# A change to a kernel

A Trainium2 kernel in raw Bass. Each change is traced through the code before it is run; then its result is given, and at the end why.

## The inputs

From the reference program:

~~~python
kernel_name = 'mk_gnn_resnorm_d4_gnn_r32_2a44a5'
~~~

The reference program's inputs, by name, type and shape:

~~~text
x: float32 [3125, 128]
src: int32 [53125]
dst: int32 [53125]
edge_type_8: int32 [53125]
L0_gnn_message_W: float32 [8, 128, 128]
L0_gnn_message_b: float32 [8, 128]
L0_gnn_gru_w_ih: float32 [384, 128]
L0_gnn_gru_w_hh: float32 [384, 128]
L0_gnn_gru_b_ih: float32 [384]
L0_gnn_gru_b_hh: float32 [384]
L1_gnn_W1: float32 [128, 128]
L1_gnn_b1: float32 [128]
L1_gnn_W2: float32 [128, 128]
L1_gnn_b2: float32 [128]
L1_gnn_c1_Wl: float32 [128, 128]
L1_gnn_c1_bl: float32 [128]
L1_gnn_c1_Wr: float32 [128, 128]
L1_gnn_c2_Wl: float32 [128, 128]
L1_gnn_c2_bl: float32 [128]
L1_gnn_c2_Wr: float32 [128, 128]
L2_gnn_weight: float32 [8, 128, 128]
L2_gnn_self_loop_weight: float32 [128, 128]
L2_gnn_bias: float32 [128]
L3_gnn_W: float32 [128, 128]
L3_gnn_att: float32 [4, 64]
L3_gnn_bias: float32 [128]
~~~

## The kernel

This version passes the check below. Parts that the changes do not touch are left out, as marked.

~~~python
import concourse.bass as bass
from concourse import mybir
from concourse.alu_op_type import AluOpType as ALU
from contextlib import ExitStack
F32 = mybir.dt.float32
BF16 = mybir.dt.bfloat16
I32 = mybir.dt.int32
ACT = mybir.ActivationFunctionType
AX = mybir.AxisListType
ds = bass.ds
P = 128
NODES, EDGES, FEAT, TYPES = 3125, 53125, 128, 8
HEADS, HEAD_F = 4, 32
TILES = -(-NODES // P)
PADN = TILES * P
FULL = NODES // P
LASTN = NODES - FULL * P
HALVES = 2
UNIT = HALVES * P
PADE = -(-EDGES // UNIT) * UNIT
PER = PADE // P
LASTP = EDGES - (P - 1) * PER
P_BITS, TYPE_BITS = P.bit_length() - 1, TYPES.bit_length() - 1
SLOTS = 8
GROUP = 5
GROUPS = TILES // GROUP
GW = GROUP * P
AW = 132
TROW = FEAT + HEADS + 6
FAR = 2.0 ** 100
EPS = 1e-5
LAG_TURN, LAG_MASK, LAG_MAX, LAG_SPREAD, LAG_LOGIT, LAG_EXP, LAG_WEIGHT, LAG_SUM, LAG_ADD = 1, 2, 3, 4, 4, 5, 5, 6, 7
LAG_LAST = 7
LEAD = 2
class Cut:
    def __init__(self, halves, uj, skew):
        self.halves, self.edges, self.skew = halves, halves * P, skew
        self.bits = self.edges.bit_length() - 1
        self.rows = PADE // self.edges
        self.units = self.rows + TILES - 1
        self.turns = self.units // SLOTS
        self.uj, self.uq = uj, self.units // uj
        assert self.uq * uj == self.units and self.uq <= P and self.turns * SLOTS == self.units
CHUNKS = Cut(1, 4, 0)
PAIRS = Cut(HALVES, 2, LAG_MAX)
assert GROUPS * GROUP == TILES and 0 < LASTP <= PER
class Unit:
    def __init__(self, cut, turn, at):
        self.cut = cut
        self.n = turn * SLOTS + at
        self.at = at
        self.slot = at % SLOTS
        self.round = turn + at // SLOTS
    def count(self, more=0, k=0):
        return self.n + (1 + more + k * CHUNKS.units)
    def gathered(self, k):
        return self.round * (16 * self.cut.halves) + (self.cut.halves + k * CHUNKS.turns) * 16
    def within(self):
        return not isinstance(self.n, int) or 0 <= self.n < self.cut.units
    def loads(self):
        return not isinstance(self.n, int) or -self.cut.skew <= self.n < self.cut.units
    def after(self, n):
        return not isinstance(self.n, int) or self.n >= n
def over_units(eng, cut, step, lag):
    for b in range(SLOTS):
        step(lambda delay: Unit(cut, 0, b - delay))
    with eng.Fori(1, cut.turns) as turn:
        for b in range(SLOTS):
            step(lambda delay: Unit(cut, turn, b - delay))
    for b in range(lag):
        step(lambda delay: Unit(cut, cut.turns, b - delay))
def build(nc, x, src, dst, etype, L0W, L0b, w_ih, w_hh, b_ih, b_hh, W1, b1, W2, b2, c1l, c1b, c1r,
          c2l, c2b, c2r, L2W, L2S, L2b, L3W, L3a, L3b, out):
    with ExitStack() as ctx:
        def sb(name, shape, dt=F32):
            return ctx.enter_context(nc.sbuf_tensor(name, shape, dt))
        def sem(name):
            return ctx.enter_context(nc.semaphore(name))
        typed_table = nc.dram_tensor("typed_table", (PADN * TYPES, FEAT), F32, kind="Internal").ap()
        node_table = nc.dram_tensor("node_table", (PADN, FEAT), F32, kind="Internal").ap()
        gat_table = nc.dram_tensor("gat_table", (PADN, TROW), F32, kind="Internal").ap()
        list_code = nc.dram_tensor("list_code", (PADE, 1), I32, kind="Internal").ap()
        list_dst = nc.dram_tensor("list_dst", (PADE, 1), I32, kind="Internal").ap()
        unit_tiles = {cut: nc.dram_tensor(f"unit_tiles{cut.halves}", (cut.units, 1), I32, kind="Internal").ap() for cut in (CHUNKS, PAIRS)}
        PS = ctx.enter_context(nc.psum_tensor("PS", [P, 8 * 512], F32))
# ... lines 86 to 133 left out
        def of_cut(name, shape, dt=F32):
            return {cut: sb(f"{name}{cut.halves}", shape(cut), dt) for cut in (CHUNKS, PAIRS)}
        pr = of_cut("pr", lambda c: [c.uq, 3, c.uj])
        prc = of_cut("prc", lambda c: [c.uq, c.uj, TILES])
# ... lines 138 to 146 left out
        tile_at = of_cut("tile_at", lambda c: [1, c.units + 4], I32)
        ix = sb("ix", [P, SLOTS, HALVES], I32)
        g = sb("g", [P, SLOTS, HALVES, TROW])
        oh = sb("oh", [P, SLOTS, HALVES, P])
        ohm = sb("ohm", [P, SLOTS, HALVES, P], BF16)
        ohT = sb("ohT", [P, SLOTS, HALVES, P], BF16)
        aT = sb("aT", [12, SLOTS, HALVES, P], BF16)
        cm = sb("cm", [P, SLOTS, 12])
        lg = sb("lg", [P, SLOTS, 3, HALVES, HEADS])
        bm = sb("bm", [P, SLOTS, 8])
        bmp = sb("bmp", [P, SLOTS, 3, 8], BF16)
        bmr = sb("bmr", [P, SLOTS, 8])
        zero8 = sb("zero8", [P, 8])
        fs = sb("fs", [P, SLOTS, HALVES, 8])
        state = sb("state", [P, TILES + 1, 8])
        wd = sb("wd", [P, SLOTS, HALVES, HEADS])
        dm = sb("dm", [P, SLOTS, HEADS])
        rescale = sb("rescale", [P, SLOTS, HEADS])
        wm = sb("wm", [P, SLOTS, HALVES, HEADS, HEAD_F + 1])
        stats = sb("stats", [P, GROUP, 6])
        mv = sb("mv", [P, GROUP, 2])
# ... lines 168 to 214 left out
        split_ready = sem("split_ready")
        spread, logits, weights, weighted = sem("spread"), sem("logits"), sem("weights"), sem("weighted")
        out_rows, out_written = sem("out_rows"), sem("out_written")
        block = ctx.enter_context(nc.Block())
# ... lines 219 to 221 left out
        def region(r, width=GW):
            return PS[:, 1024 * r:1024 * r + width]
        def bank(b, n=512, p=P):
            return PS[0:p, 512 * b:512 * b + n]
        def acc_cols(tile, n):
            return acc[:, ds(tile * AW, n)]
        @block.sync
        def _(sp):
# ... lines 230 to 239 left out
            def typed(k):
                with sp.Fori(0, GROUPS) as i:
                    for j in range(GROUP):
                        sp.wait_ge(typed_evac[k], i * (2 * GROUP) + 2 * j + 2)
                        sp.dma_start(typed_table[ds(i * (GW * TYPES) + j * P * TYPES, P * TYPES), :].rearrange("(p t) d -> p (t d)", t=TYPES),
                                     typed_out[:, j, :]).then_inc(typed_written[k][j], 16)
            def plain(k):
                with sp.Fori(0, GROUPS) as i:
                    sp.wait_ge(rows_ready[k], i + 1)
                    sp.dma_start(node_table[ds(i * GW, GW), :].rearrange("(j p) d -> p j d", p=P),
                                 rows[:, ds(i * GW, GW)].rearrange("p (j d) -> p j d", d=FEAT)).then_inc(table_written[k + 1], 16)
# ... lines 251 to 267 left out
        def _(pool):
            steps = [0]
            def link(ins):
                steps[0] += 1
                ins.then_inc(pool_seq, 1)
                pool.wait_ge(pool_seq, steps[0])
# ... lines 274 to 307 left out
            with pool.If(disorder > 0):
                pool.wait_ge(place_ready, 1)
                with pool.Fori(0, PER) as t:
                    pool.tensor_copy(scat[:, 0:1], e_pos[:, ds(t, 1)])
                    pool.tensor_copy(scat[:, 1:2], e_code[:, ds(t, 1)])
                    pool.tensor_copy(scat[:, 2:3], e_dst[:, ds(t, 1)]).then_inc(place_ready, 1)
                    pool.wait_ge(place_ready, t + 2)
                    pool.sem_inc(pace, 1)
                    pool.indirect_dma_start(list_code, bass.IndirectOffsetOnAxis(ap=scat[:, 0:1], axis=0),
                                            scat[:, 1:2], None).then_inc(scattered, 16)
                    pool.indirect_dma_start(list_dst, bass.IndirectOffsetOnAxis(ap=scat[:, 0:1], axis=0),
                                            scat[:, 2:3], None).then_inc(scattered, 16)
                    pool.wait_ge(scattered, t * 32 + 32)
                    pool.sem_inc(pace, 1)
            with pool.Else():
                pool.dma_start(list_code.rearrange("(p t) a -> p (t a)", t=PER), e_code[:, :]).then_inc(scattered, 16)
                pool.dma_start(list_dst.rearrange("(p t) a -> p (t a)", t=PER), e_dst[:, :]).then_inc(scattered, 16)
                pool.wait_ge(scattered, 32)
                pool.sem_inc(pace, 1)
            for at, cut in enumerate((CHUNKS, PAIRS)):
                pool.wait_ge(units_ready, at + 1)
                pool.sem_inc(pace, 1)
                code_rows = list_code.rearrange("(r e) a -> r (e a)", e=cut.edges)
                dst_rows = list_dst.rearrange("(r e) a -> r (e a)", e=cut.edges)
                for j in range(cut.uj):
                    where = bass.IndirectOffsetOnAxis(ap=unit_row[cut][:, j:j + 1], axis=0)
                    pool.indirect_dma_start(got_i[cut][:, j, :], None, code_rows, where).then_inc(rows_got[cut], 16)
                    pool.indirect_dma_start(got_i[cut][:, cut.uj + j, :], None, dst_rows, where).then_inc(rows_got[cut], 16)
                pool.dma_start(unit_tiles[cut].rearrange("(j p) a -> p (j a)", p=cut.uq), unit_tile[cut][:, :],
                               allow_slow_non_contiguous=True).then_inc(unit_dma, 16)
            pool.wait_ge(unit_dma, 32)
            for cut in (CHUNKS, PAIRS):
                pool.dma_start(tile_at[cut][:, cut.skew:cut.skew + cut.units], unit_tiles[cut].rearrange("n a -> a n")).then_inc(tiles_loaded, 16)
            split_step = sem("split_step")
            def split(u):
                if not u.within():
                    return
                whole, left = bm[:, u.slot, :], bmr[:, u.slot, :]
                part = [bmp[:, u.slot, n, :] for n in range(3)]
                pool.wait_ge(seg_max, u.count())
                pool.tensor_tensor(part[0], whole, zero8[:, :], ALU.add).then_inc(split_step, 1)
                pool.wait_ge(split_step, u.n * 3 + 1)
                pool.tensor_tensor(left, whole, part[0], ALU.subtract).then_inc(split_step, 1)
                pool.wait_ge(split_step, u.n * 3 + 2)
                pool.tensor_tensor(part[1], left, zero8[:, :], ALU.add).then_inc(split_step, 1)
                pool.wait_ge(split_step, u.n * 3 + 3)
                pool.tensor_tensor(part[2], left, part[1], ALU.subtract).then_inc(split_ready, 1)
            def gathers(k, cut, table, width, written, total):
                for s in written:
                    pool.wait_ge(s, total)
                def gather(u):
                    pool.wait_ge(ix_ready, u.count(0, k))
                    pool.sem_inc(pace, 1)
                    for half in range(cut.halves):
                        pool.indirect_dma_start(g[:, u.slot, half, 0:width], None, table,
                                                bass.IndirectOffsetOnAxis(ap=ix[:, u.slot, half:half + 1], axis=0))\
                            .then_inc(arrived[u.slot], 16)
                def beat(at):
                    u = at(0)
                    if u.within():
                        gather(u)
                    if k == 4:
                        split(at(LEAD + LAG_MAX))
                over_units(pool, cut, beat, LEAD + LAG_MAX if k == 4 else 0)
            gathers(0, CHUNKS, typed_table, FEAT, typed_written[0], 16 * GROUPS)
            gathers(1, CHUNKS, node_table, FEAT, [table_written[1]], 16 * GROUPS)
            gathers(2, CHUNKS, node_table, FEAT, [table_written[2]], 16 * GROUPS)
            gathers(3, CHUNKS, typed_table, FEAT, typed_written[1], 16 * GROUPS)
            gathers(4, PAIRS, gat_table, TROW, [table_written[4]], 16)
        @block.scalar
        def _(act):
            for n, w in ((W1i, W1), (W2i, W2), (C1L, c1l), (C1R, c1r), (C2L, c2l), (C2R, c2r), (L3i, L3W)):
                act.dma_start(wraw[:, n, :], w).then_inc(loaded_w, 16)
            for n, w in ((IH, w_ih), (HH, w_hh)):
                act.dma_start(wraw[:, n:n + 3, :], w.rearrange("(k p) d -> p k d", p=P)).then_inc(loaded_w, 16)
            act.dma_start(L0W_sb[:, :, :], L0W.rearrange("t h d -> h t d")).then_inc(loaded_w, 16)
            act.dma_start(L2W_sb[:, :, :], L2W.rearrange("t h d -> h t d")).then_inc(loaded_w, 16)
            act.dma_start(selfw[:, :], L2S).then_inc(loaded_w, 16)
            act.dma_start(L0b_raw[:, 0, :], L0b.rearrange("t d -> (t d)").partition_broadcast(96)).then_inc(loaded_w, 16)
            act.dma_start(L3b_bc[:, :], L3b.partition_broadcast(P)).then_inc(loaded_w, 16)
            for n, b in ((B_IH, b_ih), (B_HH, b_hh)):
                act.dma_start(bcol[:, n:n + 3], b.rearrange("(k p) -> p k", p=P), allow_slow_non_contiguous=True).then_inc(loaded_w, 16)
            for n, b in ((B1, b1), (B2, b2), (B_C1, c1b), (B_C2, c2b), (B_L2, L2b)):
                act.dma_start(bcol[:, n:n + 1], b.rearrange("(p a) -> p a", a=1), allow_slow_non_contiguous=True).then_inc(loaded_w, 16)
            act.wait_ge(att_zeroed, 1)
            for h in range(HEADS):
                for side in range(2):
                    act.dma_start(att[h * HEAD_F:(h + 1) * HEAD_F, side * HEADS + h:side * HEADS + h + 1],
                                  L3a[h, side * HEAD_F:(side + 1) * HEAD_F].rearrange("(p a) -> p a", a=1), allow_slow_non_contiguous=True).then_inc(loaded_w, 16)
            act.wait_ge(weights_turned, 1)
            act.activation(wT[:, :, :].rearrange("p k d -> p (k d)"), PS[:, 0:12 * FEAT], ACT.Copy).then_inc(weights_ready, 1)
            act.activation(w3a[:, :], bank(4, FEAT + 2 * HEADS), ACT.Copy).then_inc(weights_ready, 1)
            with act.Fori(0, GROUPS) as i:
                act.wait_ge(x_turned, i + 1)
                act.activation(xT[:, ds(i * GW, GW)], region(1), ACT.Copy).then_inc(xT_ready, 1)
            def typed(k):
                def unit(i, j, half, first):
                    u = 2 * j + half
                    act.wait_ge(typed_done[k], i * (2 * GROUP) + u + 1)
                    if not first and half == 0:
                        act.wait_ge(typed_written[k][j], i * 16)
                    act.activation(typed_out[:, j, 512 * half:512 * half + 512], bank(u % 5), ACT.Copy).then_inc(typed_evac[k], 1)
                for j in range(GROUP):
                    for half in range(2):
                        unit(0, j, half, True)
                with act.Fori(1, GROUPS) as i:
                    for j in range(GROUP):
                        for half in range(2):
                            unit(i, j, half, False)
            typed(0)
            for at, (cut, codes) in enumerate(((CHUNKS, unit_code), (PAIRS, unit_src[PAIRS]))):
# ... lines 419 to 422 left out
            def columns(k, cols):
                def beat(u):
                    u = u(0)
                    if u.after(SLOTS):
                        act.wait_ge(product, u.count(-SLOTS, k))
                    act.activation(ix[:, u.slot, 0:1], cols[:, 0, ds(u.n, 1)], ACT.Copy).then_inc(ix_ready, 1)
                over_units(act, CHUNKS, beat, 0)
            def norm(k, i):
                act.wait_ge(var_ready[k], i + 1)
                act.activation(sd[:, :], mv[:, :, 1], ACT.Sqrt, bias=epst[:, 0:1]).then_inc(std_ready[k], 1)
# ... lines 433 to 458 left out
            def sage1(i, first=False, last=False):
                if not last:
                    act.wait_ge(agg_turned[1], i + 1)
                    act.activation(mT[:, :], region(0), ACT.Copy).then_inc(agg_T[1], 1)
                if not first:
                    act.wait_ge(linear2_done[1], i)
                    act.activation(hT[:, ds(i * GW - GW, GW)], region(2), ACT.Relu, bias=bcol[:, B2:B2 + 1]).then_inc(hidden2_T[1], 1)
                if not last:
                    act.wait_ge(linear_done[1], i + 1)
                    act.activation(cT[:, :], region(1), ACT.Relu, bias=bcol[:, B_C1:B_C1 + 1]).then_inc(hidden_T[1], 1)
# ... lines 469 to 473 left out
            def sage2(i, first=False, last=False):
                if not last:
                    act.wait_ge(agg_turned[2], i + 1)
                    act.activation(mT[:, :], region(0), ACT.Copy).then_inc(agg_T[2], 1)
                if not first:
                    norm(2, i - 1)
                if not last:
                    act.wait_ge(linear_done[2], i + 1)
                    act.activation(cT[:, :], region(1), ACT.Relu, bias=bcol[:, B_C2:B_C2 + 1]).then_inc(hidden_T[2], 1)
                if not first:
                    act.wait_ge(x_again[2], i)
                    act.activation(xT[:, ds(i * GW - GW, GW)], region(3), ACT.Copy).then_inc(x_T[2], 1)
# ... lines 486 to 491 left out
            def relational(i, first=False, last=False):
                if not last:
                    act.wait_ge(linear_done[3], i + 1)
                    act.activation(cT[:, :], region(0), ACT.Relu, bias=bcol[:, B_L2:B_L2 + 1]).then_inc(hidden_T[3], 1)
                if not first:
                    norm(3, i - 1)
                    act.wait_ge(x_again[3], i)
                    act.activation(xT[:, ds(i * GW - GW, GW)], region(2), ACT.Copy).then_inc(x_T[3], 1)
# ... lines 500 to 502 left out
            relational(GROUPS, last=True)
            def beat(at):
                w = at(LEAD + LAG_EXP)
                if w.within():
                    act.wait_ge(logits, w.count())
                    act.activation(rescale[:, w.slot, :], dm[:, w.slot, :], ACT.Exp)
                    act.activation(wm[:, w.slot, :, :, HEAD_F], wd[:, w.slot, :, :], ACT.Exp).then_inc(weights, 1)
                u = at(0)
                if u.within():
                    if u.after(SLOTS):
                        act.wait_ge(weighted, u.count(-SLOTS))
                    act.activation(ix[:, u.slot, :], unit_src[PAIRS][:, :, ds(u.n, 1)].rearrange("p a b -> p (a b)"), ACT.Copy).then_inc(ix_ready, 1)
                o = at(LEAD)
                if o.within():
                    act.wait_ge(oh_ready, o.count(0, 4))
                    act.activation(oh[:, o.slot, :, :], ohm[:, o.slot, :, :], ACT.Copy, bias=1.0).then_inc(oh_float, 1)
                t = at(LEAD + LAG_TURN)
                if t.within():
                    act.wait_ge(turned, t.count())
                    act.activation(ohT[:, t.slot, :, :].rearrange("p a e -> p (a e)"), bank(0, UNIT), ACT.Identity, bias=onesf[:, 0:1])
                    act.activation(aT[:, t.slot, :, :].rearrange("p a e -> p (a e)"), PS[0:12, UNIT:2 * UNIT], ACT.Copy).then_inc(turned_sb, 1)
            over_units(act, PAIRS, beat, LEAD + LAG_LAST)
            with act.Fori(0, GROUPS) as i:
                norm(4, i)
        @block.tensor
        def _(pe):
            def turn_group(r, source, i):
                for j in range(GROUP):
                    last = pe.transpose(PS[:, 1024 * r + j * P:1024 * r + (j + 1) * P],
                                        source(i, j), identf[:, :])
                return last
            def linear(r, parts):
                for c0, n in ((0, 512), (512, GW - 512)):
                    for q, (w, feats) in enumerate(parts):
                        last = pe.matmul(PS[:, 1024 * r + c0:1024 * r + c0 + n], w, feats(c0, n),
                                         start=(q == 0), stop=(q == len(parts) - 1))
                return last
            def whole(tile):
                return lambda c0, n: tile[:, c0:c0 + n]
            def of(tile, i):
                return lambda c0, n: tile[:, ds(i * GW + c0, n)]
            def node_tile(i, j):
                return xn[:, ds(i * GW + j * P, P)]
            pe.wait_ge(const_ready, 1)
            pe.wait_ge(loaded_w, 16 * 29)
# ... lines 548 to 556 left out
            def buckets():
                pe.wait_ge(rowtot_ready, 1)
                pe.matmul(bank(6, TILES + 1), onesf[:, :], rowtot[:, :], start=True, stop=True).then_inc(bucket_sums, 1)
                pe.matmul(bank(7, TILES + 1), below[:, :], rowtot[:, :], start=True, stop=True).then_inc(bucket_base, 1)
                pe.wait_ge(bad_ready, 1)
                pe.matmul(bank(5, 1), onesf[:, :], bad[:, 0:1], start=True, stop=True).then_inc(bad_sum, 1)
            def typed(k, w):
                def unit(i, j, half, first):
                    u = 2 * j + half
                    if not (first and u < 5):
                        pe.wait_ge(typed_evac[k], i * (2 * GROUP) + u - 4)
                    last = pe.matmul(bank(u % 5), xT[:, ds(i * GW + j * P, P)],
                                     w[:, 4 * half:4 * half + 4, :].rearrange("p t d -> p (t d)"), start=True, stop=(k == 1))
                    if k == 0:
                        last = pe.matmul(bank(u % 5), onesb[:, :], L0b_parts[:, 512 * half:512 * half + 512], start=False, stop=True)
                    last.then_inc(typed_done[k], 1)
# ... lines 573 to 592 left out
            def sums(k, width):
                def beat(u):
                    u = u(0)
                    pe.wait_ge(oh_ready, u.count(0, k))
                    if u.after(4):
                        pe.wait_ge(acc_done, u.count(-4, k))
                    pe.wait_ge(arrived[u.slot], u.gathered(k))
                    pe.matmul(bank(u.slot % 4, width), oh[:, u.slot, 0, :], g[:, u.slot, 0, 0:width],
                              start=True, stop=True).then_inc(product, 1)
                over_units(pe, CHUNKS, beat, 0)
            sums(0, FEAT + 1)
            pe.wait_ge(acc_done, 1 * CHUNKS.units)
# ... lines 605 to 669 left out
            for i in range(GROUPS + 1):
# ... lines 671 to 679 left out
                if i > 0:
# ... lines 681 to 685 left out
                    WA = FEAT + 2 * HEADS
                    for j in range(GROUP):
                        at = 3072 + (j * WA if j < 3 else 512 + (j - 3) * WA)
                        last = pe.matmul(PS[:, at:at + WA], xT[:, ds(i * GW - GW + j * P, P)], w3a[:, :], start=True, stop=True)
                    last.then_inc(rows_turned_back[3], 1)
            pe.wait_ge(rows_ready[3], GROUPS)
            def beat(at):
                f = at(LAG_SPREAD)
                if f.within():
                    pe.wait_ge(split_ready, f.count())
                    if f.after(1):
                        pe.wait_ge(logits, f.count(-1))
                    for half in range(HALVES):
                        last = pe.matmul(PS[:, 2560 + 24 * half:2584 + 24 * half], ohT[:, f.slot, half, :],
                                         bmp[:, f.slot, :, :].rearrange("p k c -> p (k c)"), start=True, stop=True)
                    last.then_inc(spread, 1)
                s = at(LAG_SUM)
                if s.within():
                    pe.wait_ge(oh_float, s.count())
                    pe.wait_ge(weighted, s.count())
                    if s.after(2):
                        pe.wait_ge(acc_done, s.count(-2, 4))
                    for half in range(HALVES):
                        last = pe.matmul(bank(6 + s.slot % 2, AW), oh[:, s.slot, half, :], wm[:, s.slot, half, :, :].rearrange("p h f -> p (h f)"),
                                         start=(half == 0), stop=(half == HALVES - 1))
                    last.then_inc(product, 1)
                m = at(LAG_MASK)
                if m.within():
                    pe.wait_ge(turned_sb, m.count())
                    if m.after(2):
                        pe.wait_ge(seg_max, m.count(-2))
                    for half in range(HALVES):
                        b = 1 + 2 * (m.slot % 2) + half
                        pe.matmul(bank(b), ohm[:, m.slot, half, :], ident4[:, :, :].rearrange("p h e -> p (h e)"), start=True, stop=True)
                        for h in range(HEADS):
                            last = pe.matmul(PS[:, 512 * b + h * P:512 * b + (h + 1) * P], headsel[:, h, :], aT[:, m.slot, half, :],
                                             start=False, stop=True, skip_group_check=True)
                    last.then_inc(masked, 1)
                t = at(LAG_TURN)
                if t.within():
                    pe.wait_ge(oh_ready, t.count(0, 4))
                    if t.after(1):
                        pe.wait_ge(turned_sb, t.count(-1))
                    pe.wait_ge(arrived[t.slot], t.gathered(4))
                    for half in range(HALVES):
                        pe.matmul(PS[:, half * P:(half + 1) * P], ohm[:, t.slot, half, :], identb[:, :], start=True, stop=True)
                    for half in range(HALVES):
                        last = pe.matmul(PS[0:12, UNIT + half * P:UNIT + (half + 1) * P],
                                         g[:, t.slot, half, FEAT + HEADS:TROW].bitcast(BF16), identb[:, :], start=True, stop=True)
                    last.then_inc(turned, 1)
            over_units(pe, PAIRS, beat, LAG_LAST)
        @block.vector
        def _(dve):
            steps = [0]
            def link(ins):
                steps[0] += 1
                ins.then_inc(dve_seq, 1)
                dve.wait_ge(dve_seq, steps[0])
# ... lines 744 to 759 left out
            dve.scalar_tensor_tensor(out=e_code[:, :], in0=e_code[:, :], scalar=float(TYPES), in1=e_type[:, :],
                                     op0=ALU.mult, op1=ALU.add).then_inc(code_ready, 1)
            link(dve.tensor_single_scalar(e_bkt[:, :], e_dst[:, :], P_BITS, ALU.arith_shift_right))
            link(dve.tensor_single_scalar(e_next[:, :], e_next[:, :], P_BITS, ALU.arith_shift_right))
# ... lines 764 to 774 left out
            CNT, END, START, FIRST, LAST, NUM, PEND, PSTART, SHIFT, HAS, ZERO = range(11)
            NO, TILE, ROW = range(3)
            def units_of(cut):
# ... lines 778 to 783 left out
                link(dve.scalar_tensor_tensor(out=bk[:, NUM, :], in0=bk[:, NUM, :], scalar=1.0, in1=bk[:, HAS, :],
                                              op0=ALU.add, op1=ALU.mult))
                link(dve.tensor_tensor_scan(bk[:, PEND, :], bk[:, NUM, :], bk[:, ZERO, :], 0.0, ALU.add, ALU.add))
                link(dve.tensor_tensor(bk[:, PSTART, :], bk[:, PEND, :], bk[:, NUM, :], ALU.subtract))
# ... lines 788 to 790 left out
                def per_tile(ap):
                    return ap.unsqueeze(1).broadcast_to(shape)
                def per_unit(ap):
                    return ap.unsqueeze(2).broadcast_to(shape)
                link(dve.tensor_tensor(prc[cut][:, :, :], per_unit(pr[cut][:, NO, :]), per_tile(bk[0:cut.uq, PEND, 0:TILES]), ALU.is_ge))
                link(dve.tensor_reduce(pr[cut][:, TILE, :], prc[cut][:, :, :], AX.X, ALU.add))
                link(dve.tensor_tensor(prd[cut][:, :, :], per_unit(pr[cut][:, TILE, :]), per_tile(lane[0:cut.uq, 0:TILES]), ALU.is_equal))
                link(dve.tensor_tensor(prd[cut][:, :, :], prd[cut][:, :, :], per_tile(bk[0:cut.uq, SHIFT, 0:TILES]), ALU.mult))
                link(dve.tensor_reduce(pr[cut][:, ROW, :], prd[cut][:, :, :], AX.X, ALU.add))
                link(dve.tensor_tensor(pr[cut][:, ROW, :], pr[cut][:, ROW, :], pr[cut][:, NO, :], ALU.add))
                link(dve.tensor_copy(unit_tile[cut][:, :], pr[cut][:, TILE, :]))
                return dve.tensor_scalar(unit_row[cut][:, :], pr[cut][:, ROW, :], float(cut.rows - 1), None, ALU.min)
            dve.wait_ge(bucket_base, 1)
            link(dve.tensor_copy(bk[:, CNT, :], bank(6, TILES + 1)))
# ... lines 805 to 814 left out
            with dve.If(disorder > 0):
# ... lines 816 to 818 left out
                with dve.Fori(0, TILES + 1) as b:
# ... lines 820 to 823 left out
                    dve.scalar_tensor_tensor(out=e_cum[:, :], in0=e_cum[:, :], scalar=base[:, ds(b, 1)], in1=e_f[:, :],
                                             op0=ALU.add, op1=ALU.mult).then_inc(sort_seq, 1)
                    dve.wait_ge(sort_seq, b * 4 + 5)
                    dve.tensor_tensor(e_pos[:, :], e_pos[:, :], e_cum[:, :], ALU.add).then_inc(sort_seq, 1)
# ... lines 828 to 834 left out
            for cut in (CHUNKS, PAIRS):
# ... lines 836 to 838 left out
                link(dve.tensor_copy(got_f[cut][:, 0:cut.uj, :], got_i[cut][:, 0:cut.uj, :]))
                link(dve.tensor_scalar(pr[cut][:, TILE, :], pr[cut][:, TILE, :], float(-P), None, ALU.mult))
                for j in range(cut.uj):
                    ins = dve.tensor_scalar(got_f[cut][:, cut.uj + j, :], got_i[cut][:, cut.uj + j, :], pr[cut][:, TILE, j:j + 1], None, ALU.add)
# ... lines 843 to 846 left out
            def one_hot(k, u):
                if u.after(SLOTS):
                    dve.wait_ge(product, u.count(-SLOTS, k))
                dve.tensor_scalar(oh[:, u.slot, 0, :], lane[:, :], unit_dst[CHUNKS][:, 0, ds(u.n, 1)], None, ALU.is_equal).then_inc(oh_ready, 1)
            def one_hot_less_one(u):
                if u.after(SLOTS):
                    dve.wait_ge(product, u.count(-SLOTS, 4))
                for half in range(HALVES):
                    last = dve.tensor_scalar(ohm[:, u.slot, half, :], laneb[:, :], unit_dst[PAIRS][:, half, ds(u.n, 1)], 1.0,
                                             ALU.is_equal, ALU.subtract)
                last.then_inc(oh_ready, 1)
            tile_registers = [[dve.alloc_register(f"tile{q}_{n}") for n in range(4)] for q in range(2)]
            def tile_of(u, load):
                q, place = divmod((u.at + u.cut.skew) % 8, 4)
                if load and place == 0:
                    dve.load(tile_registers[q], tile_at[u.cut][0:1, ds(u.n + u.cut.skew, 4)])
                return dve.snap(tile_registers[q][place], min_val=0, max_val=TILES)
            def sums(k, width):
                dve.memset(acc[:, :], 0.0).then_inc(acc_zero, 1)
                dve.wait_ge(acc_zero, k + 1)
                def beat(at):
                    now, add = at(0), at(4)
                    if now.within():
                        one_hot(k, now)
                    if add.within():
                        tile = tile_of(add, True)
                        dve.wait_ge(product, add.count(0, k))
                        if add.after(1):
                            dve.wait_ge(acc_done, add.count(-1, k))
                        dve.tensor_tensor(acc_cols(tile, width), acc_cols(tile, width), bank(add.slot % 4, width),
                                          ALU.add).then_inc(acc_done, 1)
                over_units(dve, CHUNKS, beat, 4)
            class Seq:
                def __init__(self, s, per):
                    self.s, self.per, self.i, self.n = s, per, 0, 0
                def begin(self, i):
                    self.i, self.n = i, 0
                def __call__(self, ins):
                    self.n += 1
                    ins.then_inc(self.s, 1)
                    dve.wait_ge(self.s, self.i * self.per + self.n)
                def end(self):
                    assert self.n == self.per, self.n
            def norm(k, i, seq, source, target):
# ... lines 891 to 899 left out
                for j in range(GROUP):
                    ins = dve.tensor_scalar(target(i, j), source(j), mv[:, j, 0:1], rs[:, j:j + 1], ALU.subtract, ALU.mult)
                return ins
            def new_x(i, j):
                return xn[:, ds(i * GW + j * P, P)]
            sums(0, FEAT + 1)
            dve.wait_ge(acc_done, 1 * CHUNKS.units)
# ... lines 907 to 910 left out
            def gru(i, first=False, last=False):
# ... lines 912 to 916 left out
                if not last:
# ... lines 918 to 921 left out
                    seq_a(dve.scalar_tensor_tensor(out=u1[:, :], in0=region(3), scalar=bcol[:, B_HH + 2:B_HH + 3], in1=gr[:, :],
                                                   op0=ALU.add, op1=ALU.mult))
                    dve.wait_ge(gates_done, i * 4 + 4)
                    dve.tensor_tensor(u2[:, :], u1[:, :], region(0), ALU.add).then_inc(n_pre, 1)
                    dve.wait_ge(n_ready, i + 1)
                    seq_a(dve.tensor_tensor(u1[:, :], xT[:, cols], gn[:, :], ALU.subtract))
                    dve.wait_ge(gates_rz, i * 2 + 2)
                    seq_a(dve.tensor_tensor(u1[:, :], u1[:, :], gz[:, :], ALU.mult))
                    seq_a(dve.tensor_tensor(u1[:, :], u1[:, :], gn[:, :], ALU.add))
                    dve.tensor_tensor(u1[:, :], u1[:, :], xT[:, cols], ALU.add).then_inc(y_T[0], 1)
# ... lines 932 to 939 left out
            def mean(k, i):
                dve.tensor_tensor(mn[:, :].rearrange("p (j d) -> p j d", d=P),
                                  acc[:, ds(i * (GROUP * AW), GROUP * AW)].rearrange("p (j a) -> p j a", a=AW)[:, :, 0:P],
                                  rdeg[:, ds(i * GROUP, GROUP)].unsqueeze(2).broadcast_to([P, GROUP, P]), ALU.mult)\
                    .then_inc(mean_ready[k], 1)
            sums(1, FEAT)
            dve.wait_ge(acc_done, 2 * CHUNKS.units)
            def sage1(i, first=False, last=False):
                if not last:
                    if not first:
                        dve.wait_ge(agg_turned[1], i)
                    mean(1, i)
                if not first:
                    dve.wait_ge(rows_turned_back[1], i)
                    dve.tensor_copy(rows[:, ds(i * GW - GW, GW)], region(3)).then_inc(rows_ready[1], 1)
# ... lines 955 to 961 left out
            def sage2(i, first=False, last=False):
                if not last:
                    mean(2, i)
                if not first:
                    seq_sage.begin(i - 1)
                    dve.wait_ge(y_turned[2], i)
                    norm(2, i - 1, seq_sage, lambda j: PS[:, 2048 + j * P:2048 + (j + 1) * P], new_x).then_inc(x_ready[2], 1)
                    seq_sage.end()
                if not last:
                    dve.wait_ge(hidden_T[2], i + 1)
                    dve.tensor_tensor(u1[:, :], xT[:, ds(i * GW, GW)], cT[:, :], ALU.add).then_inc(y_T[2], 1)
# ... lines 973 to 975 left out
            sage2(GROUPS, last=True)
            sums(3, FEAT)
            dve.wait_ge(acc_done, 4 * CHUNKS.units)
            seq_rel = Seq(sem("dve_rel"), 2)
            rows_t = rows[:, :].rearrange("p (t d) -> p t d", d=TROW)
            def relational(i, first=False, last=False):
                if not first:
                    seq_rel.begin(i - 1)
                    dve.wait_ge(y_turned[3], i)
                    norm(3, i - 1, seq_rel, lambda j: PS[:, 1024 + j * P:1024 + (j + 1) * P], new_x).then_inc(x_ready[3], 1)
                    seq_rel.end()
                if not last:
                    dve.wait_ge(hidden_T[3], i + 1)
                    dve.tensor_tensor(u1[:, :], xT[:, ds(i * GW, GW)], cT[:, :], ALU.add).then_inc(y_T[3], 1)
                if not first:
                    dve.wait_ge(rows_turned_back[3], i)
                    WA = FEAT + 2 * HEADS
                    for at, t0, n in ((3072, 0, 3), (3584, 3, 2)):
                        p = PS[:, at:at + n * WA].rearrange("p (t d) -> p t d", d=WA)
                        dve.tensor_copy(rows[:, ds(i * (GROUP * TROW) + (t0 - GROUP) * TROW, n * TROW)].rearrange("p (t d) -> p t d", d=TROW)[:, :, 0:FEAT + HEADS],
                                        p[:, :, 0:FEAT + HEADS])
                        ins = dve.tensor_copy(state[:, ds(i * GROUP + (t0 - GROUP), n), 0:HEADS], p[:, :, FEAT + HEADS:WA])
                    ins.then_inc(rows_ready[3], 1)
            relational(0, first=True)
            with dve.Fori(1, GROUPS) as i:
                relational(i)
            relational(GROUPS, last=True)
            dve.wait_ge(rows_ready[3], GROUPS)
            score = rows_t[:, :, FEAT:FEAT + HEADS]
            part = [rows[:, :].bitcast(BF16).rearrange("p (t d) -> p t d", d=2 * TROW)[:, :, 2 * (FEAT + HEADS) + j:2 * TROW:3] for j in range(3)]
            link(dve.tensor_copy(part[0], score))
            link(dve.tensor_tensor(spl[:, 0, :, :], score, part[0], ALU.subtract))
            link(dve.tensor_copy(part[1], spl[:, 0, :, :]))
            link(dve.tensor_tensor(spl[:, 1, :, :], spl[:, 0, :, :], part[1], ALU.subtract))
            dve.tensor_copy(part[2], spl[:, 1, :, :]).then_inc(gat_rows, 1)
            dve.memset(state[:, TILES, :], 0.0)
            link(dve.tensor_tensor(spl[:, 0, :, :], score, state[:, 0:TILES, 0:HEADS], ALU.add))
            link(dve.scalar_tensor_tensor(out=state[:, 0:TILES, HEADS:2 * HEADS], in0=spl[:, 0, :, :], scalar=0.2,
                                          in1=spl[:, 0, :, :], op0=ALU.mult, op1=ALU.max))
            dve.memset(acc[:, TILES * AW:], 0.0)
            acc_f = acc[:, 0:TILES * AW].rearrange("p (t h f) -> p t h f", t=TILES, h=HEADS)
            dve.memset(acc_f[:, :, :, HEAD_F:HEAD_F + 1].rearrange("p t h f -> p (t h) f"), 1.0)
            dve.tensor_copy(acc_f[:, :, :, 0:HEAD_F], rows_t[:, :, 0:FEAT].rearrange("p t (h f) -> p t h f", h=HEADS))\
                .then_inc(acc_zero, 1)
            dve.wait_ge(acc_zero, 5)
            max_step, max_kept, logit_step, rescaled = sem("max_step"), sem("max_kept"), sem("logit_step"), sem("rescaled")
            def beat(at):
                now, m, e, w, a = at(0), at(LAG_MAX), at(LAG_LOGIT), at(LAG_WEIGHT), at(LAG_ADD)
                do_now, do_m, do_e, do_w, do_a = (u.within() for u in (now, m, e, w, a))
                f = fs[:, e.slot, :, :]
                if do_m:
                    s = m.slot
                    dve.wait_ge(masked, m.count())
                    dve.tensor_reduce(cm[:, s, 0:4], bank(1 + 2 * (s % 2), 1024).rearrange("p (a h e) -> p h a e", a=HALVES, h=HEADS),
                                      AX.XY, ALU.max).then_inc(max_step, 1)
                if m.loads():
                    tile_m = tile_of(m, True)
                if do_m:
                    here = state[:, ds(tile_m, 1), :].rearrange("p a b -> p (a b)")
                if do_a:
                    tile_a = tile_of(a, False)
                    sums_here = acc_cols(tile_a, AW)
                    if a.after(1):
                        dve.wait_ge(acc_done, a.count(-1, 4))
                    dve.tensor_tensor(sums_here.rearrange("p (h f) -> p h f", h=HEADS), sums_here.rearrange("p (h f) -> p h f", h=HEADS),
                                      rescale[:, a.slot, :].unsqueeze(2).broadcast_to([P, HEADS, HEAD_F + 1]), ALU.mult)\
                        .then_inc(rescaled, 1)
                if do_e:
                    dve.wait_ge(spread, e.count())
                    dve.tensor_reduce(f, bank(5, 24 * HALVES).rearrange("p (a k c) -> p a c k", a=HALVES, k=3), AX.X, ALU.add)\
                        .then_inc(logit_step, 1)
                if do_m:
                    if m.after(1):
                        dve.wait_ge(max_kept, m.count(-1))
                    dve.wait_ge(max_step, m.n * 5 + 1)
                    dve.tensor_tensor(cm[:, s, 4:8], cm[:, s, 0:4], here[:, 0:4], ALU.add).then_inc(max_step, 1)
                if do_e:
                    dve.wait_ge(logit_step, e.n * 4 + 1)
                    dve.tensor_tensor(lg[:, e.slot, 0, :, :], g[:, e.slot, :, FEAT:FEAT + HEADS], f[:, :, 0:4], ALU.add).then_inc(logit_step, 1)
                if do_m:
                    dve.wait_ge(max_step, m.n * 5 + 2)
                    dve.scalar_tensor_tensor(out=cm[:, s, 8:12], in0=cm[:, s, 4:8], scalar=0.2, in1=cm[:, s, 4:8],
                                             op0=ALU.mult, op1=ALU.max).then_inc(max_step, 1)
                if do_e:
                    dve.wait_ge(logit_step, e.n * 4 + 2)
                    dve.scalar_tensor_tensor(out=lg[:, e.slot, 1, :, :], in0=lg[:, e.slot, 0, :, :], scalar=0.2, in1=lg[:, e.slot, 0, :, :],
                                             op0=ALU.mult, op1=ALU.max).then_inc(logit_step, 1)
                if do_m:
                    dve.wait_ge(max_step, m.n * 5 + 3)
                    dve.tensor_tensor(bm[:, s, 4:8], cm[:, s, 8:12], here[:, 4:8], ALU.max).then_inc(max_step, 1)
                if do_e:
                    dve.wait_ge(logit_step, e.n * 4 + 3)
                    dve.tensor_tensor(lg[:, e.slot, 2, :, :], lg[:, e.slot, 1, :, :], f[:, :, 4:8], ALU.subtract).then_inc(logit_step, 1)
                if do_m:
                    dve.wait_ge(max_step, m.n * 5 + 4)
                    dve.tensor_scalar(bm[:, s, 0:4], here[:, 0:4], 1.0, None, ALU.mult).then_inc(seg_max, 1)
                    dve.tensor_tensor(dm[:, s, :], here[:, 4:8], bm[:, s, 4:8], ALU.subtract).then_inc(max_step, 1)
                if do_e:
                    dve.wait_ge(logit_step, e.n * 4 + 4)
                    dve.tensor_scalar(wd[:, e.slot, :, :], lg[:, e.slot, 2, :, :], 0.0, None, ALU.min).then_inc(logits, 1)
                if do_now:
                    one_hot_less_one(now)
                if do_m:
                    dve.wait_ge(max_step, m.n * 5 + 5)
                    dve.tensor_scalar(here[:, 4:8], bm[:, s, 4:8], 1.0, None, ALU.mult).then_inc(max_kept, 1)
                if do_a:
                    dve.wait_ge(rescaled, a.count())
                    dve.wait_ge(product, a.count(0, 4))
                    dve.tensor_tensor(sums_here, sums_here, bank(6 + a.slot % 2, AW), ALU.add).then_inc(acc_done, 1)
                if do_w:
                    dve.wait_ge(weights, w.count())
                    dve.tensor_tensor(wm[:, w.slot, :, :, 0:HEAD_F], g[:, w.slot, :, 0:FEAT].rearrange("p a (h f) -> p a h f", h=HEADS),
                                      wm[:, w.slot, :, :, HEAD_F:HEAD_F + 1].broadcast_to([P, HALVES, HEADS, HEAD_F]), ALU.mult)\
                        .then_inc(weighted, 1)
            over_units(dve, PAIRS, beat, LAG_LAST)
            dve.wait_ge(acc_done, 4 * CHUNKS.units + PAIRS.units)
            accv = acc[:, 0:TILES * AW].rearrange("p (t h f) -> p t h f", t=TILES, h=HEADS)
            link(dve.tensor_scalar(den[:, :, :], accv[:, :, :, HEAD_F], 1e-10, None, ALU.max))
            link(dve.reciprocal(den[:, :, :], den[:, :, :]))
            seq = Seq(sem("dve_out"), 5)
            with dve.Fori(0, GROUPS) as i:
                seq.begin(i)
                here = acc[:, ds(i * (GROUP * AW), GROUP * AW)].rearrange("p (q f) -> p q f", f=HEAD_F + 1)
                seq(dve.tensor_tensor(u1[:, :].rearrange("p (q f) -> p q f", f=HEAD_F), here[:, :, 0:HEAD_F],
                                      den[:, ds(i * GROUP, GROUP), :].rearrange("p t h -> p (t h)").unsqueeze(2)
                                      .broadcast_to([P, GROUP * HEADS, HEAD_F]), ALU.mult))
                seq(dve.tensor_tensor(u1[:, :].rearrange("p (j d) -> p j d", d=P), u1[:, :].rearrange("p (j d) -> p j d", d=P),
                                      L3b_bc[:, :].unsqueeze(1).broadcast_to([P, GROUP, P]), ALU.add))
                seq(dve.tensor_tensor(u1[:, :], u1[:, :], xn[:, ds(i * GW, GW)], ALU.add))
                norm(4, i, seq, lambda j: u1[:, j * P:(j + 1) * P],
                     lambda i, j: rows[:, ds(i * GW + j * P, P)]).then_inc(out_rows, 1)
                dve.wait_ge(out_rows, i + 1)
                seq.end()
_INS = ['x', 'src', 'dst', 'edge_type_8', 'L0_gnn_message_W', 'L0_gnn_message_b', 'L0_gnn_gru_w_ih', 'L0_gnn_gru_w_hh',
        'L0_gnn_gru_b_ih', 'L0_gnn_gru_b_hh', 'L1_gnn_W1', 'L1_gnn_b1', 'L1_gnn_W2', 'L1_gnn_b2', 'L1_gnn_c1_Wl',
        'L1_gnn_c1_bl', 'L1_gnn_c1_Wr', 'L1_gnn_c2_Wl', 'L1_gnn_c2_bl', 'L1_gnn_c2_Wr', 'L2_gnn_weight',
        'L2_gnn_self_loop_weight', 'L2_gnn_bias', 'L3_gnn_W', 'L3_gnn_att', 'L3_gnn_bias']
def kernel(**inputs):
    import numpy as _np
    import concourse.bacc as _bacc
    from concourse import mybir as _mybir
    from concourse.bass_utils import run_bass_kernel_spmd as _run
    nc = _bacc.Bacc("TRN2", target_bir_lowering=False, num_devices=1)
    arrays, args = {}, []
    for name in _INS:
        a = _np.ascontiguousarray(inputs[name])
        arrays[f"in_{name}_dram"] = a
        args.append(nc.dram_tensor(f"in_{name}_dram", a.shape, _mybir.dt.from_np(a.dtype), kind="ExternalInput").ap())
    args.append(nc.dram_tensor("out_0_dram", (NODES, FEAT), F32, kind="ExternalOutput").ap())
    build(nc, *args)
    r = _run(nc, [arrays], core_ids=[0])
    return r.results[0]["out_0_dram"]
~~~

## The check

Each version is built for the chip and then run in the instruction-level simulator with its race detector on. The run must end, and the outputs must be finite and agree with the reference within bounds. A version can fail by a data race, a semaphore race, a deadlock, NaN or inf, wrong values, a read of memory that it has not written, or a refusal by the build. The simulator fills memory that was never written with NaN and refuses most reads of bytes that still belong to an earlier tile.

## Change 1, to the kernel above

~~~diff
--- before.py
+++ after.py
@@ -352,6 +352,13 @@
                 pool.tensor_tensor(part[1], left, zero8[:, :], ALU.add).then_inc(split_step, 1)
                 pool.wait_ge(split_step, u.n * 3 + 3)
                 pool.tensor_tensor(part[2], left, part[1], ALU.subtract).then_inc(split_ready, 1)
+            def weigh(u):
+                if not u.within():
+                    return
+                pool.wait_ge(weights, u.count())
+                pool.tensor_tensor(wm[:, u.slot, :, :, 0:HEAD_F], g[:, u.slot, :, 0:FEAT].rearrange("p a (h f) -> p a h f", h=HEADS),
+                                   wm[:, u.slot, :, :, HEAD_F:HEAD_F + 1].broadcast_to([P, HALVES, HEADS, HEAD_F]), ALU.mult)\
+                    .then_inc(weighted, 1)
             def gathers(k, cut, table, width, written, total):
                 for s in written:
                     pool.wait_ge(s, total)
@@ -368,7 +375,8 @@
                         gather(u)
                     if k == 4:
                         split(at(LEAD + LAG_MAX))
-                over_units(pool, cut, beat, LEAD + LAG_MAX if k == 4 else 0)
+                        weigh(at(LEAD + LAG_WEIGHT))
+                over_units(pool, cut, beat, LEAD + LAG_WEIGHT if k == 4 else 0)
             gathers(0, CHUNKS, typed_table, FEAT, typed_written[0], 16 * GROUPS)
             gathers(1, CHUNKS, node_table, FEAT, [table_written[1]], 16 * GROUPS)
             gathers(2, CHUNKS, node_table, FEAT, [table_written[2]], 16 * GROUPS)
@@ -1020,8 +1028,8 @@
             dve.wait_ge(acc_zero, 5)
             max_step, max_kept, logit_step, rescaled = sem("max_step"), sem("max_kept"), sem("logit_step"), sem("rescaled")
             def beat(at):
-                now, m, e, w, a = at(0), at(LAG_MAX), at(LAG_LOGIT), at(LAG_WEIGHT), at(LAG_ADD)
-                do_now, do_m, do_e, do_w, do_a = (u.within() for u in (now, m, e, w, a))
+                now, m, e, a = at(0), at(LAG_MAX), at(LAG_LOGIT), at(LAG_ADD)
+                do_now, do_m, do_e, do_a = (u.within() for u in (now, m, e, a))
                 f = fs[:, e.slot, :, :]
                 if do_m:
                     s = m.slot
@@ -1082,11 +1090,6 @@
                     dve.wait_ge(rescaled, a.count())
                     dve.wait_ge(product, a.count(0, 4))
                     dve.tensor_tensor(sums_here, sums_here, bank(6 + a.slot % 2, AW), ALU.add).then_inc(acc_done, 1)
-                if do_w:
-                    dve.wait_ge(weights, w.count())
-                    dve.tensor_tensor(wm[:, w.slot, :, :, 0:HEAD_F], g[:, w.slot, :, 0:FEAT].rearrange("p a (h f) -> p a h f", h=HEADS),
-                                      wm[:, w.slot, :, :, HEAD_F:HEAD_F + 1].broadcast_to([P, HALVES, HEADS, HEAD_F]), ALU.mult)\
-                        .then_inc(weighted, 1)
             over_units(dve, PAIRS, beat, LAG_LAST)
             dve.wait_ge(acc_done, 4 * CHUNKS.units + PAIRS.units)
             accv = acc[:, 0:TILES * AW].rearrange("p (t h f) -> p t h f", t=TILES, h=HEADS)
~~~

### Trace

**1. The hunks in order.**
- Hunk 1 adds `weigh(u)` on Pool. It waits `weights`, reads `g[:, slot, :, 0:FEAT]` and column HEAD_F of `wm`, writes `wm[..., 0:HEAD_F]`, and increments `weighted`.
- Hunk 2 calls `weigh(at(LEAD + LAG_WEIGHT))`, a delay of 7, after `split`, and lengthens Pool's tail from 5 beats to 7.
- Hunk 3 drops `w` and `do_w` from the vector beat.
- Hunk 4 removes the vector multiply with its `dve.wait_ge(weights, w.count())` and its increment of `weighted`.
- No PSUM bank or shape changes.

**2. Is the new Pool instruction legal?** All three operands are F32 in SBUF, starting at partition 0, with free dims 2 x 4 x 32. The Trainium skill's GPSIMD page bars PSUM, and none is used. Each Q7 core handles its own 16 partitions. The neighbouring `split` works on `bmp` and `bmr`, not on `wm` or `g`, so no hazard between it and `weigh` arises. `HEAD_F` and `HALVES` are module names, and `wm`, `g`, `weights` and `weighted` exist before the block.

**3. Are there N increments of `weighted`?** Let N = PAIRS.units. For PAIRS, PADE = 53248, rows = 208, units = 208 + 25 - 1 = 232 and turns = 29.
- Prologue beat 7 weighs unit 0; beats 0 to 6 give negative numbers and return.
- Loop turn 1, b = 0 gives n = 8 - 7 = 1, slot (-7) % 8 = 1.
- The tail runs beats 232 to 238, which weigh units 225 to 231.

The total is 232, all from one engine, so a count of u + 1 can only mean units 0 to u. `split` in the added tail beats has n = 232 and 233 and returns through `within()`. `gather` is also bounded.

**4. Can the engines lock?** Middle trip, u = 100.
- Pool beat 107 does `gather(107)`, `split(102)`, `weigh(100)`.
- `gather(107)` needs ix(107) from scalar beat 107, which waits `weighted` for 99, made in Pool beat 106.
- `weigh(100)` needs weights(100) from the start of scalar beat 107, which needs logits(100) from vector beat 104.
- `split(102)` needs seg_max(102) from vector beat 105.
- Vector beat 105 needs spread(101), which is PE beat 105, first part. That needs split_ready(101), from Pool beat 106.
- PE beat 104 must end first, and its sum is unit 98: weighted(98), Pool beat 105.
- Scalar beat 107 also needs scalar beat 106 done, meaning oh_ready(104) and turned(103), from vector beat 104 and PE beat 104.

Every requirement points to earlier work. Beat 7 is the same picture with no slot waits yet. The chain never returns to itself, so no deadlock.

**5. Is `g` landed when Pool reads it, and free when refilled?** PE waits `arrived[t.slot]` for unit u in beat u+1. Its later `spread` for u leads to logits(u), then weights(u), which Pool waits for. For the refill, `gather(u+8)` waits ix_ready, whose scalar instruction waited weighted(u). That now follows Pool's own read. The vector read `g[:, e.slot, :, FEAT:FEAT + HEADS]` precedes logits(u), hence weighted(u). PE's read of the score columns precedes it too. The refill is closed by `act.wait_ge(weighted, u.count(-SLOTS))`.

**6. Is `wm` safe on reuse?** Scalar writes column HEAD_F of unit u+8 after logits(u+8), vector beat u+12. Vector waited product(u) in beat u+7, and PE's product(u) followed `pe.wait_ge(weighted, s.count())`. So the previous multiply and both previous matmuls are done. Pool's overwrite follows weights(u+8), so it is ordered the same way.

**7. What else rested on the removed wait?** Scalar issues, before the `weights` increment, `act.activation(rescale[:, w.slot, :], dm[:, w.slot, :], ACT.Exp)`. The vector engine reads `rescale[:, a.slot, :]` in beat u+7. Previously vector had waited weights(u) in beat u+5, two beats earlier. That wait has gone. The read stands after `dve.wait_ge(acc_done, a.count(-1, 4))`, the vector engine's own semaphore, and ahead of `dve.wait_ge(product, a.count(0, 4))`. Does another wait cover it?

**8. Steady state.** Vector beat u+7 begins with `dve.wait_ge(masked, m.count())` with m = u+4. PE makes masked(u+4) in beat u+6, and in that same beat its sum block, s = u, comes first and waits weighted(u). Now weighted(u) follows weights(u), which follows the `rescale` write on strict-FIFO ScalarE. For u = 0: beat 7, m = 4, PE beat 6, s = 0. For u = 100: m = 104, PE beat 106, s = 100. The read is covered up to the last unit with u+4 <= 231, that is u = 227.

**9. The tail.** Unit 228, vector beat 235: m = 232, so `do_m` is false and no `masked` wait is emitted. `m.loads()` is false also. The beat's first synchronisation is acc_done for 227, then the multiply that reads `rescale[:, 4, :]` (228 % 8 = 4). What had vector already waited for?
- Beat 234, m = 231: masked(231), PE beat 233, s = 227: gives weighted(227).
- Beat 234, a = 227: product(227), PE beat 233.
- Beat 234, e = 230: spread(230), PE beat 234, first block. It waits split_ready(230), Pool beat 235, `split` before `weigh(228)`. Pool had finished only `weigh(227)`. It also waits logits(229), the vector engine's own.

No link reaches weights(228). Scalar writes that slot in beat 235, after logits(228), made in vector beat 232. Its last increment known through PE comes from beat 234, turned_sb(231), which still precedes the write. So nothing orders scalar's write of `rescale` for unit 228 with the vector read of it.

**10. The remaining three units.** Unit 229, beat 236: the last external waits are spread(231) and product(228), which cover weights up to 228 only. Unit 230 has product(229) behind it and unit 231 has product(230). Each read lacks its own weights count. The `product` wait for the same unit would imply it but stands later, before the addition. Reads in slots 4 to 7 are therefore unordered.

**11. Reuse in the other direction.** Vector writes `dm` for u+8 in beat u+11, after masked(u+8), whose PE beat u+10 follows the sum of u+4 and therefore weights(u). In the last writes, unit 231 at beat 234, masked(231) still exists. `wd` in beat u+12 has product(u) behind it. Both stay closed.

**12. Weighing.** Counts, progress, `g` and `wm` hold. The fault is the lost ordering of `rescale` in the last four pair units, where `masked` no longer stands in for `weights`. It is missing from the order on every schedule, although scalar would often be early enough for the number to be right. The forecast is that the race detector reports a scalar write against a vector read of `rescale`, before any wrong value matters.

Verdict before the run: it fails with a data race (chance of passing: 8 in 100).

### Result

The version failed with a data race.

~~~text
RaceCondition: Single-core race (core 0)
READ(rescale) without proper synchronization with prior op WRITE(rescale) which is Activation instruction #3370, but this READ is only synchronized with Activation instructions through #3369.
Prior Instruction I-2189 : ACT Activation wait:S[logits]>=229 out=[dt.float32@rescale_set+16:[[32, 128], [1, 4]]] in=[dt.float32@dm_set+16:[[32, 128], [1, 4]], 0, 1, 0] func=ActivationFunctionType.Exp 
Current Instruction I-7044 : DVE TensorTensor out=[dt.float32@acc_set:R[DVE_tmp_7049][[3432, 128], [1, 132]]] in=[dt.float32@acc_set:R[DVE_tmp_7049][[3432, 128], [1, 132]], dt.float32@rescale_set+16:[[32, 128], [1, 4], [0, 33]]] op=AluOpType.mult  update:S[rescaled]++1
~~~

## Trying a fix

Step 9 found it: the prior Activation's `logits` >= 229 is unit 228, and `rescale_set+16` is slot 4 times HEADS, both there and in the current DVE multiply. The multiply needs its own `weights` count before reading; this also covers units 229 to 231 of step 10.

~~~diff
--- before.py
+++ after.py
@@ -1044,4 +1044,5 @@
                     tile_a = tile_of(a, False)
                     sums_here = acc_cols(tile_a, AW)
+                    dve.wait_ge(weights, a.count())
                     if a.after(1):
                         dve.wait_ge(acc_done, a.count(-1, 4))
~~~

ScalarE writes `rescale` before the `wm` exponential that increments `weights`, so count u + 1 orders the read for every unit, tail included. Scalar beat u+7 needs only `logits` from vector beat u+4 and earlier beats' work, so vector beat u+7 cannot be waiting on itself. `weights` has one producer and reaches 232. The Pool multiply stays. The remaining risk is a second race in Pool's tail that the first report hid; the traced reuse orders make that unlikely. Chance of passing: 93 in 100.

The patched version passed the check.

The run confirms that the wait on `weights` orders the `rescale` read and that no second fault was hidden; the patched version was not run on a chip. It cures the fault and keeps Pool's `weigh`. Through unit 227 the new wait repeats an order that `masked` already carried. It gives up only starting the rescaling multiply before the same unit's `wm` exponential has ended. The code shows no further place to mend.

## Why change 1 failed

A reader on another engine needs a semaphore wait that reaches the writer. Before the change `dve.wait_ge(weights, w.count())` did this for `rescale` two beats ahead of its read, since the increment follows the write in ScalarE's strict FIFO. The Trainium skill's architecture overview calls unsynchronized access to shared memory a real hazard, so a chip has the same missing order; whether the scalar write would arrive late there is not run.

The trace in hindsight. The verdict and the forecast race were right, by the true cause. Step 7 found the second duty of the removed wait and step 9 decided it: "nothing orders scalar's write of `rescale` for unit 228 with the vector read of it". Recounted, 232 units, 29 turns and the last covered unit 227 hold. The patched version keeps Pool's `weigh` unchanged, which settles in the simulator the doubts over `wm`, `g` and progress. That units 229 to 231 race too is inferred from step 10, since the run stopped at the first report.

To carry over. When work with its wait moves to another engine, list at least every buffer that the awaited engine, or an engine or DMA that it had waited for, wrote before that increment and the old engine still reads or writes, and every buffer that they read and the old engine still overwrites. Check that another wait orders each pair, and test the last units too, where waits for younger units that covered them are no longer issued.
